# A change to a kernel

A Trainium2 kernel in raw Bass. Each change is traced through the code before it is run; then its result is given, and at the end why.

## The inputs

From the reference program:

~~~python
kernel_name = 'mk_metaformer_d1_conv_nchw512_c7bd1d'
~~~

The reference program's inputs, by name, type and shape:

~~~text
x: float32 [8, 512, 32, 32]
L0_conv_Wq: float32 [512, 512]
L0_conv_bq: float32 [512]
L0_conv_Wk: float32 [512, 512]
L0_conv_bk: float32 [512]
L0_conv_Wv: float32 [512, 512]
L0_conv_bv: float32 [512]
L0_conv_Wo: float32 [512, 512]
L0_conv_bo: float32 [512]
L0_ffn_Wa: float32 [3, 160, 160]
L0_ffn_ba: float32 [3, 160]
L0_ffn_Ws: float32 [3, 160, 160]
L0_ffn_bs: float32 [3, 160]
~~~

## The kernel

This version passes the check below. Parts that the changes do not touch are left out, as marked.

~~~python
from contextlib import ExitStack
import concourse.bass as bass
from concourse import mybir
ALU = mybir.AluOpType
ACT = mybir.ActivationFunctionType
AX = mybir.AxisListType
F32 = mybir.dt.float32
F32R = mybir.dt.float32r
P = 128
N_IMG, C, HW = 8, 512, 1024
HEADS = 8
D = C // HEADS
CT = C // P
ST = HW // P
NCH = HW // 512
STEPS = HEADS * ST
GE = 160
TAIL = GE - P
SEL = 112
NF = 32
ROUND = 12582912.0
QSCALE = 1.0 / 8.0
def f32(ap):
    return ap.bitcast(F32)
def build(nc, x, wqk, bqk, wv, wo, bv, bo_rep, w0, w0mask, w1, w2, ident_d, ramp_d, iota_d, out):
    ctx = ExitStack()
    with ctx:
        def sb(name, shape, dt=F32, c=ctx):
            return c.enter_context(nc.sbuf_tensor(name, shape, dt))
        def ps(name, shape, c, dt=F32):
            return c.enter_context(nc.psum_tensor(name, shape, dt))
        def sem(name):
            return ctx.enter_context(nc.semaphore(name))
        wqk_s = nc.dram_tensor("wqk_split", (HEADS, P, 2, CT * P), F32, kind="Internal").ap()
        wv_s = nc.dram_tensor("wv_split", (P, 2, CT * C), F32, kind="Internal").ap()
        wo_s = nc.dram_tensor("wo_split", (P, 2, CT * C), F32, kind="Internal").ap()
        ident = sb("ident", [P, P])
        b_qk = sb("b_qk", [P, HEADS])
        b_v = sb("b_v", [P, HEADS])
        bo_all = sb("bo_all", [P, C])
        ramp = sb("ramp", [P, 16])
        iota = sb("iota", [P, 16])
        W0 = sb("W0", [NF, 3, P], F32R)
        W1H = sb("W1H", [P, 3, 2 * P], F32R)
        W1L = sb("W1L", [P, 3, 2 * P], F32R)
        W2S = sb("W2S", [P, 2, P], F32R)
        OT = sb("OT", [P, CT, HW])
        names = """f_x b_wo f_wv f_wqk0 f_wqk1 f_tok f_copy f_stat f_var f_std f_norm f_back f_hi f_lo f_v f_vhi f_vlo
                   f_qk f_qk_hi f_qk_lo f_kdup0 f_kdup1
                   a_w0 a_w1 a_scores a_max a_exp a_recip a_norm a_tr a_hi a_lo a_pv a_obot a_o a_proj a_proj_out a_proj_hi
                   a_proj_lo a_qk
                   b_x0 b_x1 b_x2 b_x3 b_bias b_ohi b_olo b_y b_res b_tok b_copy b_stat b_var b_std b_sel b_scale b_vec b_feat
                   b_ft b_ftc b_l0 b_h1hi b_h1lo b_l1 b_h2hi b_h2lo b_l2 b_yf b_yt b_add b_back b_out b_store""".split()
        S = {n: sem(n) for n in names}
        nums = sorted(s.num for s in S.values())
        assert nums == list(range(nums[0], nums[0] + len(nums)))
        loaded = range(nums[0], nums[0] + 2)
# ... lines 58 to 60 left out
        XH = sb("XH", [P, CT, HW], F32R)
        WO = nc.alloc_sbuf_tensor_at("WO", [P, 2, CT, C], F32R, offset=at_XH)
        at_XL = nc.sbuf_base
        XL = sb("XL", [P, CT, HW], F32R)
        X = nc.alloc_sbuf_tensor_at("X", [P, CT, HW], F32, offset=at_XL)
        assert at_XH % 32 == 0 and at_XL - at_XH == CT * HW * 4
        at_VS = nc.sbuf_base
        VS = sb("VS", [P, ST, HEADS, 2 * D], F32R)
        T = {
# ... lines 70 to 73 left out
            "WQ": [sb(f"WQ{i}", [P, 2, CT, P], F32R) for i in range(2)],
            "OT": OT, "ident": ident, "b_qk": b_qk, "b_v": b_v, "bo_all": bo_all, "ramp": ramp, "iota": iota,
            "W0": W0, "W1H": W1H, "W1L": W1L, "W2S": W2S,
        }
# ... lines 78 to 91 left out
        with ExitStack() as pc:
# ... lines 93 to 102 left out
            w2r = sb("w2r", [P, 2, P - 4], F32, pc)
            small = [(b_v[D:P, :], bv), (bo_all[:, :], bo_rep), (b_qk[:, :], bqk), (ramp[:, :], ramp_d),
                     (iota[:, :], iota_d), (w0r[:, :], w0), (w0m[:, :], w0mask), (w1r[:, :], w1),
                     (w2r[:, :, :], w2)]
            raw_q = raw[:, :].rearrange("p (a b) -> p a b", b=P)[:, :, 0:D]
            WV = T["WV"]
            with nc.Block() as block:
                @block.sync
                def _(sp):
# ... lines 112 to 122 left out
                    sp.wait_ge(s_w_lo, 2)
                    for k, half in enumerate((hi, lo)):
                        sp.dma_start(wqk_s[:, :, k, :].rearrange("h p n -> p h n"),
                                     f32(half[:, :].rearrange("p (h n) -> p h n", h=HEADS))).then_inc(S["wqk_out"], 16)
                    sp.wait_ge(s_w_lo, 3)
                    for k in range(2):
# ... lines 129 to 132 left out
                def _(act):
                    act.wait_ge(s_v_in, 16)
                    act.activation(WV[0], rawv[:, :, :], ACT.Copy).then_inc(s_w_hi, 1)
                    act.wait_ge(s_scaled, 1)
                    act.activation(hi[:, :], raw[:, :], ACT.Copy).then_inc(s_w_hi, 1)
                    act.wait_ge(s_o_in, 16)
                    act.activation(WO[:, 0, :, :], rawo[:, :, :], ACT.Copy).then_inc(s_w_hi, 1)
                    act.wait_ge(s_small_in, 16 * len(small))
                    act.activation(w0h[:, :], w0r[:, :], ACT.Copy).then_inc(s_w_hi, 1)
                    act.activation(W1H[:, :, :].rearrange("p a b -> p (a b)"), w1r[:, :], ACT.Copy)\
                       .then_inc(s_w_hi, 1)
                    act.activation(W2S[:, :, 0:4], w2r[:, :, 0:4], ACT.Copy).then_inc(s_w_hi, 1)
                @block.vector
                def _(dve):
# ... lines 147 to 167 left out
                    dve.scalar_tensor_tensor(out=W0[:, :, :].rearrange("p a b -> p (a b)"), in0=f32(w0h[:, :]),
                                             scalar=w0m[:, 0:1], in1=w0l[:, :], op0=ALU.mult, op1=ALU.add)
            between(nc, "first", S, dram, T, None, 0)
        nc.all_engine_barrier(sems_to_clear=loaded)
# ... lines 172 to 179 left out
def between(nc, tag, S, dram, T, done, nxt):
    with ExitStack() as c:
        X1 = None
        if done is not None:
            X1 = c.enter_context(nc.sbuf_tensor(f"X1_{tag}", [P, CT, HW], F32))
        norms(nc, tag, S, dram, T, X1, done, nxt)
        network(nc, tag, S, dram, T, X1, done, nxt)
def qk_project(pe, bank, W, XH, XL, chunk, part=(0, 12)):
    passes = [(w, xx, k) for w, xx in ((0, XH), (1, XH), (0, XL)) for k in range(CT)]
    for n in range(*part):
        w, xx, k = passes[n]
        mm = pe.matmul(bank, W[:, w, k, :], xx[:, k, chunk * 512:(chunk + 1) * 512],
                       start=(n == 0), stop=(n == len(passes) - 1))
    return mm
def rstd_of(dve, s_done, s_std, std, r, tmp, nb, mean, eps_var, base):
    n = base
    def step(ins):
        nonlocal n
        ins.then_inc(s_done, 1)
        n += 1
        dve.wait_ge(s_done, n)
# ... lines 201 to 203 left out
    step(dve.tensor_tensor(tmp, tmp, eps_var, ALU.mult))
    step(dve.tensor_scalar(tmp, tmp, -0.5, 1.5, ALU.mult, ALU.add))
    step(dve.tensor_tensor(r, r, tmp, ALU.mult))
    step(dve.scalar_tensor_tensor(out=nb, in0=mean, scalar=-1.0, in1=r, op0=ALU.mult, op1=ALU.mult))
    return n
def norms(nc, tag, S, dram, T, X1, done, nxt):
    back, front = done is not None, nxt is not None
    with ExitStack() as c:
        def sb(name, shape, dt=F32):
            return c.enter_context(nc.sbuf_tensor(f"{name}_{tag}", shape, dt))
        def bank(name):
            return c.enter_context(nc.psum_tensor(f"{name}_{tag}", [P, 512], F32))
        OT, XH, XL, WO, X, ident = (T[k] for k in ("OT", "XH", "XL", "WO", "X", "ident"))
        if back:
            OH = sb("OH", [P, CT, HW], F32R)
            OL = sb("OL", [P, CT, HW], F32R)
        if front:
            XT = T["XT"]
# ... lines 222 to 234 left out
        def tokens(s, t):
            e = 2 * (s % CT) + s // CT
            return X[:, t, :].rearrange("p (m e) -> p e m", e=2 * CT)[:, e, :]
        @block.sync
        def _(sp):
            if back:
                for t in range(CT):
                    sp.dma_start(X1[:, t, :], dram["x"][done, :, t, :]).then_inc(S[f"b_x{t}"], 16)
            if front and back:
                for k in range(2):
                    sp.dma_start(f32(T["WV"][k].rearrange("p k n -> p (k n)")), dram["wv"][:, k, :])\
# ... lines 246 to 253 left out
        def _(pe):
            for o in order:
                n = int(o[1]) if o[1].isdigit() else 0
                if o[0] == "O":
                    t, half = divmod(n, NCH)
                    if n == 0:
                        pe.wait_ge(S["b_wo"], 32)
                    if half == 0:
                        pe.wait_ge(S["b_olo"], t + 1)
                    if n >= 2:
                        pe.wait_ge(S["b_res"], n - 1)
                    passes = [(z, w, k) for z, w in ((OH, 0), (OL, 0), (OH, 1)) for k in range(CT)]
                    for m, (z, w, k) in enumerate(passes):
                        rows = z[:, k, t * 2 * P:(t + 1) * 2 * P].rearrange("p (c two) -> p c two", two=2)[:, :, half]
                        mm = pe.matmul(po[n % 2][:, :], rows, WO[:, w, k, :], start=(m == 0), stop=(m == 11))
                    mm.then_inc(S["b_y"], 1)
                elif o[0] == "T":
                    if n == 0:
# ... lines 272 to 274 left out
                    for t in range(CT):
                        mm = pe.transpose(pt[n % 3][:, t * P:(t + 1) * P], tokens(n, t), ident[:, :])
                    mm.then_inc(S["f_tok"], 1)
                elif o[0] == "B":
                    pe.wait_ge(S["f_norm"], n + 1)
                    if n >= 3:
                        pe.wait_ge(S["f_lo"], n - 2)
                    for t in range(CT):
                        mm = pe.transpose(pt[n % 3][:, t * P:(t + 1) * P], XT[:, n, t * P:(t + 1) * P], ident[:, :])
                    mm.then_inc(S["f_back"], 1)
        @block.scalar
        def _(act):
            for o in order:
                n = int(o[1]) if o[1].isdigit() else 0
                bank_tile = pt[n % 3][:, :].rearrange("p (t n) -> p t n", t=CT)
                if o[0] == "H":
                    rows = slice(n * 2 * P, (n + 1) * 2 * P)
                    act.activation(OH[:, :, rows], OT[:, :, rows], ACT.Copy).then_inc(S["b_ohi"], 1)
                elif o[0] == "T":
                    act.wait_ge(S["f_tok"], n + 1)
# ... lines 295 to 298 left out
                elif o[0] == "B":
                    if n == 0 and not back:
                        act.wait_ge(S["wo_out"], 32)
                    act.wait_ge(S["f_back"], n + 1)
                    act.activation(XH[:, :, n * P:(n + 1) * P], bank_tile, ACT.Copy).then_inc(S["f_hi"], 1)
        @block.vector
        def _(dve):
            for o in order:
                n = int(o[1]) if o[1].isdigit() else 0
                if o[0] == "H":
                    rows = slice(n * 2 * P, (n + 1) * 2 * P)
                    dve.wait_ge(S["b_ohi"], n + 1)
                    dve.tensor_tensor(OL[:, :, rows], OT[:, :, rows], f32(OH[:, :, rows]), ALU.subtract)\
                       .then_inc(S["b_olo"], 1)
                elif o[0] == "O":
                    t, half = divmod(n, NCH)
                    xs = X1[:, t, half * 512:(half + 1) * 512]
                    dve.wait_ge(S["b_y"], n + 1)
                    dve.wait_ge(S["b_bias"], n + 1)
                    dve.tensor_tensor(xs, po[n % 2][:, :], xs, ALU.add).then_inc(S["b_res"], 1)
                elif o[0] == "T":
                    dve.wait_ge(S["f_copy"], n + 1)
                    dve.bn_stats(stats[:, n, :], XT[:, n, :]).then_inc(S["f_stat"], 1)
                elif o == "LN":
# ... lines 323 to 325 left out
                    dve.wait_ge(S["f_stat"], 2 * ST)
                    dve.tensor_scalar(ev[:, :], mv[:, :, 1], 1e-6, None, ALU.add).then_inc(S["f_var"], 1)
                    rstd_of(dve, S["f_var"], S["f_std"], std[:, :], r[:, :], tmp[:, :], nb[:, :],
                            mv[:, :, 0], ev[:, :], 1)
                elif o[0] == "B":
                    dve.wait_ge(S["f_hi"], n + 1)
                    cs = slice(n * P, (n + 1) * P)
                    dve.tensor_tensor(XL[:, :, cs], pt[n % 3][:, :].rearrange("p (t n) -> p t n", t=CT),
                                      f32(XH[:, :, cs]), ALU.subtract).then_inc(S["f_lo"], 1)
        @block.gpsimd
        def _(pool):
            if back:
                for t in range(CT):
                    pool.wait_ge(S[f"b_x{t}"], 16)
                    for half in range(NCH):
                        xs = X1[:, t, half * 512:(half + 1) * 512]
                        pool.tensor_tensor(xs, xs, T["bo_all"][:, :], ALU.add).then_inc(S["b_bias"], 1)
            if front:
                pool.wait_ge(S["f_var"], 7)
                for s in range(ST):
                    pool.tensor_scalar(XT[:, s, :], XT[:, s, :], r[:, s:s + 1], nb[:, s:s + 1], ALU.mult, ALU.add)\
                        .then_inc(S["f_norm"], 1)
def network(nc, tag, S, dram, T, X1, done, nxt):
    back, front = done is not None, nxt is not None
    with ExitStack() as c:
        def sb(name, shape, dt=F32):
            return c.enter_context(nc.sbuf_tensor(f"{name}_{tag}", shape, dt))
        def bank(name):
            return c.enter_context(nc.psum_tensor(f"{name}_{tag}", [P, 512], F32))
        XH, XL, VS, QS, WQ = (T[k] for k in ("XH", "XL", "VS", "QS", "WQ"))
        KH, KL = ([z[:, i, :] for z in T["KHL"]] for i in range(2))
        ident, b_qk, W0, W1H, W1L, W2S = (T[k] for k in ("ident", "b_qk", "W0", "W1H", "W1L", "W2S"))
        WV = T["WV"]
        if back:
            XN = sb("XN", [P, ST, SEL])
# ... lines 361 to 375 left out
            XNR = sb("XNR", [P, ST, 2], F32R)
            XNL = sb("XNL", [P, ST, 2])
            G = sb("G", [P, ST, 2, 5])
            F = sb("F", [P, ST, 2, NF])
            FT = sb("FT", [NF, 2 * HW], F32R)
# ... lines 381 to 384 left out
            YF = sb("YF", [8, 2 * HW])
            Y8 = sb("Y8", [P, 2 * ST, 8])
            Y4 = sb("Y4", [P, 2 * ST, 4])
            YS = sb("YS", [P, ST, 2, 2])
            YR = sb("YR", [P, ST, 2])
            EQ = sb("EQ", [P, ST, 2, 16])
            CY = sb("CY", [P, ST])
# ... lines 392 to 395 left out
        NQ = 4
# ... lines 397 to 402 left out
        def tile(s):
            return X1[:, :, s * P:(s + 1) * P]
        projected = [o for o in order if o[0] in "VQ"]
        @block.sync
        def _(sp):
# ... lines 408 to 414 left out
            if back:
                for n in range(NCH):
                    sp.wait_ge(S["b_out"], 4 * (n + 1))
                    cs = slice(n * 512, (n + 1) * 512)
                    sp.dma_start(dram["out"][done, :, :, cs], X1[:, :, cs]).then_inc(S["b_store"], 16)
                if not front:
                    sp.wait_ge(S["b_store"], 16 * NCH)
        @block.gpsimd
        def _(pool):
            if back:
                pool.wait_ge(S["b_sel"], 1)
                for s in range(ST):
                    pool.tensor_scalar(tile(s), tile(s), r1[:, s:s + 1], nb[:, s:s + 1], ALU.mult, ALU.add)\
                        .then_inc(S["b_scale"], 1)
        @block.tensor
        def _(pe):
            for o in order:
                n = int(o[1:])
                if o[0] in "VQ":
# ... lines 434 to 439 left out
                    if o[0] == "V":
                        if n == 0 and back:
                            pe.wait_ge(S["f_wv"], 32)
                        passes = [(z, w, k) for z, w in ((XH, 0), (XL, 0), (XH, 1)) for k in range(CT)]
                        for m, (z, w, k) in enumerate(passes):
                            mm = pe.matmul(pv[i % 2][:, :], z[:, k, n * P:(n + 1) * P], WV[w][:, k, :],
                                           start=(m == 0), stop=(m == len(passes) - 1))
                        mm.then_inc(S["f_v"], 1)
                    else:
                        h, chunk = divmod(n, NCH)
                        pe.wait_ge(S[f"f_wqk{h}"], 16)
                        qk_project(pe, pv[i % 2][:, :], WQ[h], XH, XL, chunk).then_inc(S["f_qk"], 1)
                elif o[0] == "T":
                    if n >= 2:
                        pe.wait_ge(S["b_copy"], n - 1)
                    for t in range(CT):
                        mm = pe.transpose(pa[n % 2][:, t * P:(t + 1) * P], X1[:, t, n * P:(n + 1) * P], ident[:, :])
                    mm.then_inc(S["b_tok"], 1)
                elif o[0] == "F":
                    if n == 0:
# ... lines 460 to 463 left out
                    for k in range(4):
                        nib, s = divmod(4 * n + k, ST)
                        mm = pe.transpose(pa[n % 2][0:NF, k * P:(k + 1) * P], F[:, s, nib, :], ident[:, :])
                    mm.then_inc(S["b_ft"], 1)
                elif o[0:2] == "L0":
                    q = int(o[2])
# ... lines 470 to 475 left out
                elif o[0:2] == "L1":
# ... lines 477 to 479 left out
                    for m in range(2):
# ... lines 481 to 483 left out
                        for k in range(3):
                            if m == 0:
                                pe.wait_ge(S["b_h1lo"], 3 * q + k + 1)
                            K = P if k < 2 else 2 * TAIL + 2
                            for w, hh in ((W1H, H1H), (W1L, H1H), (W1H, H1L)):
                                mm = pe.matmul(pa[m][:, :], w[0:K, k, m * P:(m + 1) * P], hh[q % 2][0:K, k, :],
                                               start=(i == 0), stop=(i == 8))
                                i += 1
                        mm.then_inc(S["b_l1"], 1)
                elif o[0:2] == "L2":
                    q = int(o[2])
# ... lines 495 to 497 left out
                    for m in range(2):
                        K = P if m == 0 else TAIL + 2
                        pe.matmul(py[:, :], W2S[0:K, m, :], H2H[0:K, m, :], start=(m == 0), stop=False)
                        mm = pe.matmul(py[:, :], W2S[0:K, m, :], H2L[0:K, m, :], start=False, stop=(m == 1))
                    mm.then_inc(S["b_l2"], 1)
                elif o[0] == "Y":
                    pe.wait_ge(S["b_yf"], NQ)
                    for j in range(2 * ST):
                        mm = pe.transpose(pa[0][:, 8 * j:8 * j + 8], YF[:, j * P:(j + 1) * P], ident[0:8, 0:8])
                    mm.then_inc(S["b_yt"], 1)
                elif o[0] == "R":
                    if n == 0:
# ... lines 510 to 512 left out
                    for t in range(CT):
                        mm = pe.transpose(pa[n % 2][:, t * P:(t + 1) * P], X1[:, t, n * P:(n + 1) * P], ident[:, :])
                    mm.then_inc(S["b_back"], 1)
        @block.scalar
        def _(act):
            for o in order:
# ... lines 519 to 524 left out
                elif o[0] == "Q":
                    h, chunk = divmod(n, NCH)
                    cs = slice(chunk * 512, (chunk + 1) * 512)
                    if n == 0 and not back:
                        act.wait_ge(S["wv_out"], 32)
                    act.wait_ge(S["f_qk"], n + 1)
                    act.activation(QS[h][0:D, cs], pv[i % 2][0:D, :], ACT.Identity, bias=b_qk[0:D, h:h + 1])
                    act.activation(KH[h][D:P, cs], pv[i % 2][D:P, :], ACT.Identity, bias=b_qk[D:P, h:h + 1])\
                       .then_inc(S["f_qk_hi"], 1)
                elif o[0] == "T":
# ... lines 535 to 544 left out
                elif o[0:2] == "L0":
                    q = int(o[2])
                    for m in range(3):
                        act.wait_ge(S["b_l0"], 3 * q + m + 1)
                        if q >= 2 and m == 0:
                            act.wait_ge(S["b_l1"], 2 * (q - 1))
                        act.activation(H1H[q % 2][:, m, :], ph[m][:, :], ACT.Relu).then_inc(S["b_h1hi"], 1)
                elif o[0:2] == "L1":
                    q = int(o[2])
                    for m in range(2):
                        act.wait_ge(S["b_l1"], 2 * q + m + 1)
                        if q >= 1 and m == 0:
                            act.wait_ge(S["b_l2"], q)
                        act.activation(H2H[:, m, :], pa[m][:, :], ACT.Relu).then_inc(S["b_h2hi"], 1)
# ... lines 559 to 567 left out
        def _(dve):
            if not back:
                dve.memset(T["OT"][:, 0, 0:1], 0.0).then_inc(S["b_store"], 16 * NCH)
            count = [0]
            def step(ins):
                ins.then_inc(S["b_vec"], 1)
                count[0] += 1
                dve.wait_ge(S["b_vec"], count[0])
            def rstd():
                dve.wait_ge(S["b_stat"], ST)
                for s in range(ST):
                    dve.bn_aggr(mv[:, s, :], stats[:, s, :]).then_inc(S["b_stat"], 1)
                dve.wait_ge(S["b_stat"], 2 * ST)
                dve.tensor_scalar(ev[:, :], mv[:, :, 1], 1e-5, None, ALU.add).then_inc(S["b_var"], 1)
                dve.memset(F[:, :, :, :], 0.0)
                dve.memset(G[:, :, :, :], 1.0)
                rstd_of(dve, S["b_var"], S["b_std"], std[:, :], r[:, :], tmp[:, :], nb[:, :],
                        mv[:, :, 0], ev[:, :], 1)
                step(dve.tensor_scalar(r1[:, :], r[:, :], 1.0, None, ALU.add))
            def select():
                for s in range(ST):
                    last = dve.tensor_scalar(XN[:, s, :], X1[:, 0, s * P:s * P + SEL], r[:, s:s + 1], nb[:, s:s + 1],
                                             ALU.mult, ALU.add)
                last.then_inc(S["b_sel"], 1)
                dve.wait_ge(S["b_sel"], 1)
            def nibbles():
                group = above[:, :, :].rearrange("p s (g k) -> p (s g) k", k=16)
                step(dve.tensor_scalar(above[:, :, :], XN[:, :, 16:80], 0.5, None, ALU.is_gt))
                step(dve.tensor_tensor(group, group, T["ramp"][:, :].unsqueeze(1).to_broadcast([P, ST * 4, 16]),
                                       ALU.mult))
                flat = idx[:, :, :, :].rearrange("p s a b -> p (s a b)")
                step(dve.tensor_reduce(flat, group, AX.X, ALU.max))
                step(dve.tensor_scalar(tmp16[:, :], flat, -1.0, 16.0, ALU.mult, ALU.add))
                step(dve.scalar_tensor_tensor(out=flat, in0=flat, scalar=0.5, in1=tmp16[:, :],
                                              op0=ALU.is_gt, op1=ALU.mult))
            def features():
# ... lines 604 to 606 left out
                dve.tensor_copy(XNR[:, :, :], XN[:, :, 105:107])
                step(dve.tensor_scalar(mtmp[:, :, 1], cmp3[:, :, 1], -1.0, 1.0, ALU.mult, ALU.add))
                step(dve.tensor_tensor(mask[:, :, 1], mtmp[:, :, 0], mtmp[:, :, 1], ALU.mult))
                dve.tensor_tensor(active[:, :], mask[:, :, 0], mask[:, :, 1], ALU.add)
                dve.tensor_tensor(XNL[:, :, :], XN[:, :, 105:107], f32(XNR[:, :, :]), ALU.subtract)
                for nib in range(2):
# ... lines 613 to 625 left out
            def results():
                dve.wait_ge(S["b_yt"], 1)
                step(dve.tensor_copy(Y8[:, :, :].rearrange("p j k -> p (j k)"), pa[0][:, 0:16 * ST]))
                step(dve.tensor_tensor(Y4[:, :, :], Y8[:, :, 0:4], Y8[:, :, 4:8], ALU.add))
                for nib in range(2):
                    for v in range(2):
# ... lines 632 to 634 left out
                for nib in range(2):
                    y = Y4[:, nib * ST:(nib + 1) * ST, :].rearrange("p s (v e) -> p s v e", e=2)
                    last = dve.tensor_tensor(YS[:, :, nib, :], y[:, :, :, 0], y[:, :, :, 1], ALU.add)
                step(last)
                step(dve.tensor_scalar(YR[:, :, :], YS[:, :, :, 0], -1.0, 16.0, ALU.max, ALU.min))
                step(dve.tensor_scalar(YR[:, :, :], YR[:, :, :], ROUND, None, ALU.add))
                step(dve.tensor_scalar(YR[:, :, :], YR[:, :, :], ROUND, None, ALU.subtract))
                step(dve.tensor_scalar(YR[:, :, :], YR[:, :, :], 0.0, 15.0, ALU.max, ALU.min))
                step(dve.scalar_tensor_tensor(out=YR[:, :, :], in0=YR[:, :, :], scalar=1.0,
                                              in1=active[:, :].unsqueeze(2).to_broadcast([P, ST, 2]),
                                              op0=ALU.add, op1=ALU.mult))
                step(dve.tensor_scalar(YR[:, :, :], YR[:, :, :], -1.0, None, ALU.add))
                dve.tensor_scalar(CY[:, :], YS[:, :, 1, 1], 0.5, None, ALU.is_gt)
                for nib in range(2):
# ... lines 649 to 653 left out
                dve.scalar_tensor_tensor(out=wide[:, :, 0:32], in0=EQ[:, :, :, :].rearrange("p s n k -> p s (n k)"),
                                         scalar=2.0, in1=wide[:, :, 0:32], op0=ALU.mult, op1=ALU.add)
                dve.tensor_tensor(wide[:, :, 32], wide[:, :, 32], CY[:, :], ALU.add).then_inc(S["b_add"], 1)
            for o in order:
                n = int(o[1:])
# ... lines 659 to 663 left out
                elif o[0] == "Q":
                    h, chunk = divmod(n, NCH)
                    dve.wait_ge(S["f_qk_hi"], n + 1)
                    split_qk(dve, pv[i % 2], QS[h], KH[h], KL[h], b_qk[:, h:h + 1], chunk)\
# ... lines 668 to 672 left out
                    rstd()
                elif o == "S1":
                    select()
                elif o == "S2":
                    nibbles()
                elif o == "S3":
                    features()
                elif o == "S4":
                    results()
                elif o[0:2] == "L0":
                    q = int(o[2])
                    for m in range(3):
                        dve.wait_ge(S["b_h1hi"], 3 * q + m + 1)
                        dve.scalar_tensor_tensor(out=H1L[q % 2][:, m, :], in0=ph[m][:, :], scalar=0.0,
                                                 in1=f32(H1H[q % 2][:, m, :]), op0=ALU.max, op1=ALU.subtract)\
                           .then_inc(S["b_h1lo"], 1)
                elif o[0:2] == "L1":
                    q = int(o[2])
                    for m in range(2):
                        dve.wait_ge(S["b_h2hi"], 2 * q + m + 1)
                        dve.scalar_tensor_tensor(out=H2L[:, m, :], in0=pa[m][:, :], scalar=0.0,
                                                 in1=f32(H2H[:, m, :]), op0=ALU.max, op1=ALU.subtract)\
                           .then_inc(S["b_h2lo"], 1)
def split_qk(dve, bank, QSb, KHb, KLb, bias, n):
    cs = slice(n * 512, (n + 1) * 512)
    dve.scalar_tensor_tensor(out=QSb[D:P, cs], in0=bank[0:D, :], scalar=bias[0:D, :], in1=f32(QSb[0:D, cs]),
                             op0=ALU.add, op1=ALU.subtract)
    return dve.scalar_tensor_tensor(out=KLb[D:P, cs], in0=bank[D:P, :], scalar=bias[D:P, :],
                                    in1=f32(KHb[D:P, cs]), op0=ALU.add, op1=ALU.subtract)
def attention(nc, tag, S, dram, T, nxt):
    with ExitStack() as c:
        def sb(name, shape, dt=F32):
            return c.enter_context(nc.sbuf_tensor(f"{name}_{tag}", shape, dt))
        XH, XL, VS, QS, WQ = (T[k] for k in ("XH", "XL", "VS", "QS", "WQ"))
        KH, KL = ([z[:, i, :] for z in T["KHL"]] for i in range(2))
        ident, b_qk, b_v, OT = (T[k] for k in ("ident", "b_qk", "b_v", "OT"))
        PH = [sb(f"PH{i}", [P, ST, 512], F32R) for i in (1, 0)][::-1]
        PL = [sb(f"PL{i}", [P, ST, 512], F32R) for i in range(2)]
        PR = [sb(f"PR{i}", [P, HW]) for i in range(2)]
        OB = [sb(f"OB{i}", [D, 512]) for i in range(2)]
        QK = sb("QK", [P, 512])
        HL = sb("HL", [P, 2, 512], F32R)
        nmax = sb("nmax", [P, STEPS])
        rsum = sb("rsum", [P, STEPS])
        rinv = sb("rinv", [P, STEPS])
        pS = [c.enter_context(nc.psum_tensor(f"pS{i}_{tag}", [P, HW], F32)) for i in range(2)]
        pT = [c.enter_context(nc.psum_tensor(f"pT{i}_{tag}", [P, 512], F32)) for i in range(2)]
        pJ = c.enter_context(nc.psum_tensor(f"pJ_{tag}", [P, 512], F32))
        pO = c.enter_context(nc.psum_tensor(f"pO_{tag}", [P, 512], F32))
        block = c.enter_context(nc.Block())
        def projection(g):
            head, r = (g + 6) // ST + 1, (g + 6) % ST
            if head <= 2:
                return (2, 1, 4 * (g - 1), 4 * g) if 1 <= g <= 3 else None
            return (head, r // 4) + ((0, 2), (2, 5), (5, 10), (10, 12))[r % 4] if head < HEADS else None
        def copying(g):
            head, r = (g + 2) // ST + 1, (g + 2) % ST
            if head <= 2:
                return (2, g // 4) if g in (0, 4) else None
            return (head, r // 4) if r % 4 == 0 and head < HEADS else None
        def splitting(g):
            return {0: (2, 0), 8: (2, 1)}.get(g) if g < 14 else copying(g)
        @block.sync
        def _(sp):
            def weights(h):
                sp.dma_start(f32(WQ[h % 2][:, :, :, :].rearrange("p a k n -> p a (k n)")), dram["wqk"][h])\
                  .then_inc(S[f"a_w{h % 2}"], 16)
            for h in range(2, HEADS):
                sp.wait_ge(S["a_scores"], ST * (h - 1))
                for n in range(NCH):
                    cs = slice(n * 512, (n + 1) * 512)
                    sp.wait_ge(S["a_proj_lo"], NCH * (h - 2) + n + 1)
                    for half in range(2):
                        ps = slice(half * D, (half + 1) * D)
                        sp.dma_start(f32(QS[h % 2][ps, cs]), f32(HL[0:D, half, :])).then_inc(S["a_qk"], 16)
                        sp.dma_start(f32(T["KHL"][h % 2][ps, :, cs]), f32(HL[D:P, :, :])).then_inc(S["a_qk"], 16)
                if h + 2 < HEADS:
# ... lines 750 to 756 left out
                    sp.dma_start(T["X"][:, t, :], dram["x"][nxt, :, t, :]).then_inc(S["f_x"], 16)
            sp.wait_ge(S["a_qk"], 64 * NCH * (HEADS - 2))
        @block.tensor
        def _(pe):
            def scores(g):
                h, t = divmod(g, ST)
                if t == 0 and h < 2:
                    pe.wait_ge(S[f"f_kdup{h}"], 16)
                if t == 0 and h >= 2:
                    pe.wait_ge(S["a_qk"], 64 * NCH * (h - 1))
                if g >= 2:
                    pe.wait_ge(S["a_exp"], g - 1)
                q = QS[h % 2][:, t * P:(t + 1) * P]
                for n in range(NCH):
                    cs = slice(n * 512, (n + 1) * 512)
                    pe.matmul(pS[g % 2][:, cs], q, KH[h % 2][:, cs], start=True, stop=False)
                    mm = pe.matmul(pS[g % 2][:, cs], q, KL[h % 2][:, cs], start=False, stop=True)
                mm.then_inc(S["a_scores"], 1)
            def turn(g):
                pe.wait_ge(S["a_norm"], g + 1)
                for half in range(2):
                    if g >= 1:
                        pe.wait_ge(S["a_lo"], 2 * (g - 1) + half + 1)
                    for k in range(4):
                        kb = 4 * half + k
                        mm = pe.transpose(pT[half][:, k * P:(k + 1) * P], PR[g % 2][:, kb * P:(kb + 1) * P],
                                          ident[:, :])
                    mm.then_inc(S["a_tr"], 1)
            def project(h, chunk, *part):
                if part[0] == 0:
                    pe.wait_ge(S[f"a_w{h % 2}"], 16 * (h // 2))
                    if 2 * (h - 2) + chunk > 0:
                        pe.wait_ge(S["a_proj_out"], 2 * (h - 2) + chunk)
                mm = qk_project(pe, pJ[:, :], WQ[h % 2], XH, XL, chunk, part)
                if part[1] == 12:
                    mm.then_inc(S["a_proj"], 1)
            def values(ck, part):
                h = ck // 2
                if part[0] == 0:
                    pe.wait_ge(S["a_lo"], 8 * (ck + 1))
                    if ck >= 1:
                        pe.wait_ge(S["a_o"], ck)
                for kb in range(*part):
                    v = VS[:, kb, h, :]
                    pe.matmul(pO[:, :], v, PH[ck % 2][:, kb, :], start=(kb == 0), stop=False)
                    mm = pe.matmul(pO[:, :], v, PL[ck % 2][:, kb, :], start=False, stop=(kb == ST - 1))
                if part[1] == ST:
                    mm.then_inc(S["a_pv"], 1)
            scores(0)
            scores(1)
            project(2, 0, 0, 12)
            for g in range(STEPS + 4):
                if g + 2 < STEPS:
                    scores(g + 2)
                if g >= 4 and g % 4 > 0:
                    values(g // 4 - 1, ((0, 3), (3, 6), (6, 8))[g % 4 - 1])
                if g < STEPS:
                    turn(g)
                if projection(g):
                    project(*projection(g))
        @block.scalar
        def _(act):
            def exp(g):
                act.wait_ge(S["a_max"], g + 1)
                if g >= 2:
                    act.wait_ge(S["a_tr"], 2 * (g - 1))
                act.activation(PR[g % 2][:, :], pS[g % 2][:, :], ACT.Exp, bias=nmax[:, g:g + 1],
                               accum_out=rsum[:, g:g + 1]).then_inc(S["a_exp"], 1)
            exp(0)
            for g in range(STEPS + 5):
                if g + 1 < STEPS:
                    exp(g + 1)
                if g >= 8 and g % 4 == 0:
                    ck = g // 4 - 2
                    act.wait_ge(S["a_pv"], ck + 1)
                    if ck >= 2:
                        act.wait_ge(S["a_o"], ck - 1)
                    act.activation(OB[ck % 2][:, :], pO[D:P, :], ACT.Identity,
                                   bias=b_v[D:P, ck // 2:ck // 2 + 1]).then_inc(S["a_obot"], 1)
                if copying(g):
                    h, n = copying(g)
                    i = NCH * (h - 2) + n
                    act.wait_ge(S["a_proj"], i + 1)
                    if i > 0:
                        act.wait_ge(S["a_proj_lo"], i)
                    act.activation(QK[:, :], pJ[:, :], ACT.Identity, bias=b_qk[:, h:h + 1])\
                       .then_inc(S["a_proj_out"], 1)
                if g < STEPS:
                    ck = g // 4
                    if ck >= 2:
                        act.wait_ge(S["a_pv"], ck - 1)
                    elif g == 4:
                        act.wait_ge(S["b_store"], 16 * NCH)
                    for half in range(2):
                        act.wait_ge(S["a_tr"], 2 * g + half + 1)
                        act.activation(PH[ck % 2][:, 4 * half:4 * half + 4, (g % 4) * P:(g % 4 + 1) * P],
                                       pT[half][:, :].rearrange("p (k n) -> p k n", k=4), ACT.Copy)\
                           .then_inc(S["a_hi"], 1)
                if splitting(g):
                    h, n = splitting(g)
                    i = NCH * (h - 2) + n
                    act.wait_ge(S["a_proj_out"], i + 1)
                    if i > 0:
                        act.wait_ge(S["a_qk"], 64 * i)
                    act.activation(HL[:, 0, :], QK[:, :], ACT.Copy).then_inc(S["a_proj_hi"], 1)
        @block.vector
        def _(dve):
            def rowmax(g):
                dve.wait_ge(S["a_scores"], g + 1)
                dve.tensor_reduce(nmax[:, g:g + 1], pS[g % 2][:, :], AX.X, ALU.max, negate=True)\
                   .then_inc(S["a_max"], 1)
            def recip(g):
                dve.wait_ge(S["a_exp"], g + 1)
                dve.reciprocal(rinv[:, g:g + 1], rsum[:, g:g + 1]).then_inc(S["a_recip"], 1)
            rowmax(0)
            rowmax(1)
            recip(0)
            for g in range(STEPS + 5):
                if g + 2 < STEPS:
                    rowmax(g + 2)
                if g + 1 < STEPS:
                    recip(g + 1)
                if g >= 8 and g % 4 == 0:
                    ck = g // 4 - 2
                    hh, n = divmod(ck, 2)
                    dve.wait_ge(S["a_obot"], ck + 1)
                    dve.tensor_tensor(OT[n * D:(n + 1) * D, :, hh * P:(hh + 1) * P],
                                      pO[0:D, :].rearrange("d (j m) -> d j m", j=CT),
                                      OB[ck % 2][:, :].rearrange("d (j m) -> d j m", j=CT), ALU.add).then_inc(S["a_o"], 1)
                if g < STEPS:
                    ck = g // 4
                    for half in range(2):
                        ks = slice(4 * half, 4 * half + 4)
                        qs = slice((g % 4) * P, (g % 4 + 1) * P)
                        dve.wait_ge(S["a_hi"], 2 * g + half + 1)
                        dve.tensor_tensor(PL[ck % 2][:, ks, qs], pT[half][:, :].rearrange("p (k n) -> p k n", k=4),
                                          f32(PH[ck % 2][:, ks, qs]), ALU.subtract).then_inc(S["a_lo"], 1)
        @block.gpsimd
        def _(pool):
            for g in range(STEPS):
                pool.wait_ge(S["a_recip"], g + 1)
                pool.tensor_scalar(PR[g % 2][:, :], PR[g % 2][:, :], rinv[:, g:g + 1], 1.0, ALU.mult, ALU.mult)\
                    .then_inc(S["a_norm"], 1)
                if g >= 1 and splitting(g - 1):
                    h, n = splitting(g - 1)
                    i = NCH * (h - 2) + n
                    pool.wait_ge(S["a_proj_hi"], i + 1)
                    pool.tensor_tensor(HL[:, 1, :], QK[:, :], f32(HL[:, 0, :]), ALU.subtract)\
                        .then_inc(S["a_proj_lo"], 1)
def kernel(x, L0_conv_Wq, L0_conv_bq, L0_conv_Wk, L0_conv_bk, L0_conv_Wv, L0_conv_bv, L0_conv_Wo, L0_conv_bo,
           L0_ffn_Wa, L0_ffn_ba, L0_ffn_Ws, L0_ffn_bs):
    import numpy as np
    import concourse.bacc as bacc
    from concourse.bass_utils import run_bass_kernel_spmd
    f = np.float32
    x, wq, bq, wk, bk, wv, bv, wo, bo, wa, ba, ws, bs = [
        np.asarray(a) for a in (x, L0_conv_Wq, L0_conv_bq, L0_conv_Wk, L0_conv_bk, L0_conv_Wv, L0_conv_bv,
                                L0_conv_Wo, L0_conv_bo, L0_ffn_Wa, L0_ffn_ba, L0_ffn_Ws, L0_ffn_bs)]
    def by_channel(w):
        return w.T.reshape(CT, P, -1).transpose(1, 0, 2)
    q4, k4 = (by_channel(w).reshape(P, CT, HEADS, D).transpose(0, 2, 1, 3) for w in (wq, wk))
    wqk = np.concatenate([q4, k4], axis=3).reshape(P, -1)
    bqk = np.concatenate([bq.reshape(HEADS, D).T, bk.reshape(HEADS, D).T], axis=0)
    w0 = np.zeros((NF, 3, P), f)
    for net, (w, b) in enumerate(((wa, ba), (ws, bs))):
        cols = [w[0][:, i] for i in (0, 1, 35, 36)] + [b[0]]
        rows = [(5 * net + i, i) for i in range(5)] + [(10 + 5 * net + i, i) for i in range(5)]
        rows += [(20 + 2 * net + i, 2 + i) for i in range(2)] + [(24 + 2 * net + i, 2 + i) for i in range(2)]
        for row, i in rows:
            w0[row, net, :] = cols[i][0:P]
# ... lines 927 to 944 left out
    arrays = {
# ... lines 946 to 957 left out
        "ramp": np.tile(np.arange(16, 0, -1, dtype=f)[None, :], (P, 1)),
        "iota": np.tile(np.arange(16, dtype=f)[None, :], (P, 1)),
    }
    arrays = {"in_" + k: np.ascontiguousarray(v) for k, v in arrays.items()}
    nc = bacc.Bacc("TRN2", target_bir_lowering=False, num_devices=1)
    aps = [nc.dram_tensor(k, v.shape, mybir.dt.from_np(v.dtype), kind="ExternalInput").ap()
           for k, v in arrays.items()]
    out = nc.dram_tensor("out_0", (N_IMG, C, HW), F32, kind="ExternalOutput").ap()
# ... lines 966 to 969 left out
~~~

## The check

Each version is built for the chip and then run in the instruction-level simulator with its race detector on. The run must end, and the outputs must be finite and agree with the reference within bounds. A version can fail by a data race, a semaphore race, a deadlock, NaN or inf, wrong values, a read of memory that it has not written, or a refusal by the build. The simulator fills memory that was never written with NaN and refuses most reads of bytes that still belong to an earlier tile.

## Change 1, to the kernel above

~~~diff
--- before.py
+++ after.py
@@ -18,6 +18,7 @@
 TAIL = GE - P
 SEL = 112
 NF = 32
+GQ = 256
 ROUND = 12582912.0
 QSCALE = 1.0 / 8.0
 def f32(ap):
@@ -706,10 +707,10 @@
         XH, XL, VS, QS, WQ = (T[k] for k in ("XH", "XL", "VS", "QS", "WQ"))
         KH, KL = ([z[:, i, :] for z in T["KHL"]] for i in range(2))
         ident, b_qk, b_v, OT = (T[k] for k in ("ident", "b_qk", "b_v", "OT"))
-        PH = [sb(f"PH{i}", [P, ST, 512], F32R) for i in (1, 0)][::-1]
-        PL = [sb(f"PL{i}", [P, ST, 512], F32R) for i in range(2)]
+        PH = [sb(f"PH{i}", [P, ST, GQ], F32R) for i in (1, 0)][::-1]
+        PL = [sb(f"PL{i}", [P, ST, GQ], F32R) for i in range(2)]
         PR = [sb(f"PR{i}", [P, HW]) for i in range(2)]
-        OB = [sb(f"OB{i}", [D, 512]) for i in range(2)]
+        OB = [sb(f"OB{i}", [D, GQ]) for i in range(2)]
         QK = sb("QK", [P, 512])
         HL = sb("HL", [P, 2, 512], F32R)
         nmax = sb("nmax", [P, STEPS])
@@ -791,25 +792,25 @@
                 if part[1] == 12:
                     mm.then_inc(S["a_proj"], 1)
             def values(ck, part):
-                h = ck // 2
-                if part[0] == 0:
-                    pe.wait_ge(S["a_lo"], 8 * (ck + 1))
-                    if ck >= 1:
-                        pe.wait_ge(S["a_o"], ck)
-                for kb in range(*part):
+                h, o = ck // 4, pO[:, (ck % 2) * GQ:(ck % 2 + 1) * GQ]
+                if part == 0:
+                    pe.wait_ge(S["a_lo"], 4 * (ck + 1))
+                    if ck >= 2:
+                        pe.wait_ge(S["a_o"], ck - 1)
+                for kb in range(4 * part, 4 * part + 4):
                     v = VS[:, kb, h, :]
-                    pe.matmul(pO[:, :], v, PH[ck % 2][:, kb, :], start=(kb == 0), stop=False)
-                    mm = pe.matmul(pO[:, :], v, PL[ck % 2][:, kb, :], start=False, stop=(kb == ST - 1))
-                if part[1] == ST:
+                    pe.matmul(o, v, PH[ck % 2][:, kb, :], start=(kb == 0), stop=False)
+                    mm = pe.matmul(o, v, PL[ck % 2][:, kb, :], start=False, stop=(kb == ST - 1))
+                if part == 1:
                     mm.then_inc(S["a_pv"], 1)
             scores(0)
             scores(1)
             project(2, 0, 0, 12)
-            for g in range(STEPS + 4):
+            for g in range(STEPS + 3):
                 if g + 2 < STEPS:
                     scores(g + 2)
-                if g >= 4 and g % 4 > 0:
-                    values(g // 4 - 1, ((0, 3), (3, 6), (6, 8))[g % 4 - 1])
+                if g >= 3:
+                    values((g - 3) // 2, (g - 3) % 2)
                 if g < STEPS:
                     turn(g)
                 if projection(g):
@@ -826,13 +827,13 @@
             for g in range(STEPS + 5):
                 if g + 1 < STEPS:
                     exp(g + 1)
-                if g >= 8 and g % 4 == 0:
-                    ck = g // 4 - 2
+                if g >= 5 and g % 2 == 1 and g <= STEPS + 3:
+                    ck = (g - 5) // 2
                     act.wait_ge(S["a_pv"], ck + 1)
                     if ck >= 2:
                         act.wait_ge(S["a_o"], ck - 1)
-                    act.activation(OB[ck % 2][:, :], pO[D:P, :], ACT.Identity,
-                                   bias=b_v[D:P, ck // 2:ck // 2 + 1]).then_inc(S["a_obot"], 1)
+                    act.activation(OB[ck % 2][:, :], pO[D:P, (ck % 2) * GQ:(ck % 2 + 1) * GQ], ACT.Identity,
+                                   bias=b_v[D:P, ck // 4:ck // 4 + 1]).then_inc(S["a_obot"], 1)
                 if copying(g):
                     h, n = copying(g)
                     i = NCH * (h - 2) + n
@@ -842,14 +843,14 @@
                     act.activation(QK[:, :], pJ[:, :], ACT.Identity, bias=b_qk[:, h:h + 1])\
                        .then_inc(S["a_proj_out"], 1)
                 if g < STEPS:
-                    ck = g // 4
+                    ck = g // 2
                     if ck >= 2:
                         act.wait_ge(S["a_pv"], ck - 1)
-                    elif g == 4:
+                    elif g == 0:
                         act.wait_ge(S["b_store"], 16 * NCH)
                     for half in range(2):
                         act.wait_ge(S["a_tr"], 2 * g + half + 1)
-                        act.activation(PH[ck % 2][:, 4 * half:4 * half + 4, (g % 4) * P:(g % 4 + 1) * P],
+                        act.activation(PH[ck % 2][:, 4 * half:4 * half + 4, (g % 2) * P:(g % 2 + 1) * P],
                                        pT[half][:, :].rearrange("p (k n) -> p k n", k=4), ACT.Copy)\
                            .then_inc(S["a_hi"], 1)
                 if splitting(g):
@@ -876,18 +877,18 @@
                     rowmax(g + 2)
                 if g + 1 < STEPS:
                     recip(g + 1)
-                if g >= 8 and g % 4 == 0:
-                    ck = g // 4 - 2
-                    hh, n = divmod(ck, 2)
+                if g >= 5 and g % 2 == 1 and g <= STEPS + 3:
+                    ck = (g - 5) // 2
+                    hh, n, j = ck // 4, ck // 2 % 2, 2 * (ck % 2)
                     dve.wait_ge(S["a_obot"], ck + 1)
-                    dve.tensor_tensor(OT[n * D:(n + 1) * D, :, hh * P:(hh + 1) * P],
-                                      pO[0:D, :].rearrange("d (j m) -> d j m", j=CT),
-                                      OB[ck % 2][:, :].rearrange("d (j m) -> d j m", j=CT), ALU.add).then_inc(S["a_o"], 1)
+                    dve.tensor_tensor(OT[n * D:(n + 1) * D, j:j + 2, hh * P:(hh + 1) * P],
+                                      pO[0:D, (ck % 2) * GQ:(ck % 2 + 1) * GQ].rearrange("d (j m) -> d j m", j=2),
+                                      OB[ck % 2][:, :].rearrange("d (j m) -> d j m", j=2), ALU.add).then_inc(S["a_o"], 1)
                 if g < STEPS:
-                    ck = g // 4
+                    ck = g // 2
                     for half in range(2):
                         ks = slice(4 * half, 4 * half + 4)
-                        qs = slice((g % 4) * P, (g % 4 + 1) * P)
+                        qs = slice((g % 2) * P, (g % 2 + 1) * P)
                         dve.wait_ge(S["a_hi"], 2 * g + half + 1)
                         dve.tensor_tensor(PL[ck % 2][:, ks, qs], pT[half][:, :].rearrange("p (k n) -> p k n", k=4),
                                           f32(PH[ck % 2][:, ks, qs]), ALU.subtract).then_inc(S["a_lo"], 1)
~~~

### Trace

1. Diff, in order.
   - `GQ = 256`: a new constant.
   - `PH`, `PL`, `OB`: free size 512 becomes 256. PH and PL go from 16 KiB to 8 KiB each per partition, OB from 2 KiB to 1 KiB.
   - PE `values`: 32 chunks of 256 queries. `o` is a column half of `pO`. Waits are `a_lo >= 4*(ck+1)` and `a_o >= ck-1`, in two parts of 4 key blocks.
   - PE loop: `STEPS + 3` trips, with values called from g=3.
   - ACT evacuation: odd g from 5 to 67, reads a half of `pO[D:P]`, bias column `ck // 4`.
   - ACT PH copy: `ck = g // 2`, `b_store` wait moved from g=4 to g=0.
   - DVE evacuation: same odd g, writes `OT[..., j:j+2, ...]`.
   - DVE PL: `ck = g // 2`, slots of 128 inside 256.

2. Trip counts. STEPS = 64. The PE's last trip is g=66: (66-3)//2 = 31, part 1. Its first is g=3: chunk 0, part 0. The ACT and DVE loops run to g=68 and evacuate at g=5 (ck 0) through g=67 (ck 31). That is 32 chunks of 256, equal to 64 steps of 128. The counts match.

3. Index mapping. For ck=5: head 1, n = 5//2%2 = 0, j = 2. The queries are g=10 and 11, that is t=2 and 3 of head 1, or queries 256..511. The old code put query j*128+m of half n at `OT[n*D.., j, hh*P+m]`; j=2 and 3 with n=0 agree. For ck=31: head 7, n=1, j=2, queries 768..1023. Bias column 31//4 = 7. `values` reads `VS[:, kb, h, :]` with h = ck//4. Shapes: DVE out [64,2,128], pO view [64,2,128], OB view [64,2,128]. Values are right if the accesses are ordered.

4. Do the PH and PL slots get reused too early? ACT at g=4 (ck=2) waits `a_pv >= 1`, so values(0) is done before PH[0] is overwritten. At g=62 (ck=31) it waits `a_pv >= 30`, so chunk 29, the previous user of PH[1], is done. PL is written only after `a_hi` of the same half, which ACT raises after that wait. PE reads after `a_lo >= 4*(ck+1)`: chunk 0 needs 4 increments, from g=0 and 1 with two each. Closed.

5. Does PH now overlay the X1 bytes still being stored? X1 is CT*HW*4 = 16 KiB, the first tensor opened in `between`. In attention the list opens PH1 first and then PH0. Before, PH1 alone was 16 KiB and was first written at g=4, where the `b_store` wait stood. Now PH1 and PH0 together take those 16 KiB, and PH0 is first written at g=0. ACT waits `b_store` at g=0 ahead of its first PH write, because `ck >= 2` is false and `elif g == 0` is true. PL starts past 16 KiB. When there is no back half, the memset raises `b_store` by 16*NCH. Closed.

6. Is there a cycle of waits? PE at g=2ck+3 needs `a_lo` of step 2ck+1, whose turn was issued two trips earlier, and `a_o >= ck-1`, which is chunk ck-2 evacuated by DVE in trip 2ck+1. ACT trip 2ck+5 needs `a_pv >= ck+1`, raised by PE in trip 2ck+4, before that trip's turn. PE trip 2ck+4 issues scores(2ck+6), needing `a_exp >= 2ck+5`, that is exp(2ck+4) in ACT trip 2ck+3. All point backwards. At the end, ACT g=67 needs `a_pv >= 32`, from PE g=66. No deadlock.

7. OB reuse: ACT for ck waits `a_o >= ck-1`, so the DVE read of chunk ck-2 is done. Closed.

8. Accumulation bits. `pO` is [P,512] fp32, 2 KiB, exactly one bank. `start=(kb == 0)` on one half clears the bits of the whole bank, as the Trainium skill's PSUM page states. Groups run one after the other on PE: values(ck-1,1) in trip 2ck+2 closes chunk ck-1 before values(ck,0) in trip 2ck+3. Only bits are cleared, so finished data in the other half stays. The result is not harmed this way.

9. The two halves share a bank. Is a PE write to one half ordered against reads of the other? Take ck=1: PE in trip g=5 issues `pe.matmul(o, ...)` on columns 256..511. Its own waits are `a_lo >= 8` and no `a_o` wait at all, since `ck >= 2` is false. Chunk 0 is evacuated in ACT trip g=5 from `pO[D:P, 0:256]` after `a_pv >= 1`, and in DVE trip g=5 from `pO[0:D, 0:256]` after `a_obot >= 1`.

10. Could another wait order them? Before values(1,0), PE in trip 5 has waited `a_exp >= 6` in scores(7), which is exp(5), issued in ACT trip 4. The ACT read of chunk 0 comes in trip 5 after exp(6), whose increment is number 7. Turn(4) waits `a_norm >= 5` and `a_lo` up to 8, from steps 0..3. None of these follows ACT trip 5 or DVE trip 5. In the other direction, ACT has waited `a_pv >= 1`, raised in PE trip 4, and, in exp(6), `a_tr >= 10`, raised by turn(4) in the same PE trip. So nothing orders the reads of chunk 0 with the matmuls of chunk 1.

11. A middle trip: ck=16, PE g=35 waits `a_o >= 15`, meaning chunks 0..14. Chunk 15 is read by ACT and DVE in their trips 35, and PE's `a_exp >= 36` covers exp(35) from ACT trip 34. Again unordered. For ck=31 the last start is at g=65 with `a_o >= 30`, and chunk 30 is read in trip 65. The pattern repeats for every chunk but the first.

12. Does that matter when the columns are disjoint? V is 2*D = 128 columns wide, so the matmul writes all 128 partitions, four quadrants. ACT reads partitions 64..127 and DVE 0..63. The Trainium skill's PSUM page says that a PE write and a ScalarE or VectorE read of one bank and quadrant at once collide, even on disjoint columns, and that guarding goes by bank and quadrant. The old `a_o >= ck` wait gave that guard; `ck-1` drops it.

13. ACT against DVE on the bank: DVE's read of chunk ck-1 precedes its `a_lo` for the same trip. ACT's read of chunk ck comes two trips later, after an `a_tr` whose turn needed that `a_lo`. Ordered.

14. Weighing. Indices, counts, slot reuse, the X1 overlay and liveness all close. What stays open is the `pO` bank: matmuls of chunk ck against the ACT and DVE reads of chunk ck-1, first at g=5. Bytes never overlap, so values would look right if only bytes were compared; that is the remaining doubt. The missing order holds in the wait graph, so a bank-level race report is the forecast.

Verdict before the run: it fails with a data race (chance of passing: 14 in 100).

### Result

The version failed with a data race.

~~~text
PsumBankConflict: PSUM bank conflict (core 0): Activation READ(pO_loop) and the earlier PE WRITE(pO_loop) both use PSUM bank 7, partitions 64-95, and nothing orders them: the earlier instruction is PE instruction #328 and engine Activation is only synchronized with PE instructions through #316.
Prior Instruction I-866 :  PE Matmult out=[dt.float32@pO_loop_set+256:[[512, 128], [1, 256]]] in=[dt.float32r@PL1_loop_set+768:[[2048, 128], [1, 256]], dt.float32r@VS_set+3072:[[8192, 128], [1, 128]]] start_tensor_calc=False stop_tensor_calc=False tile_size=(128, 128) tile_position=(0, 0) 
Current Instruction I-2542 : ACT Activation wait:S[a_pv]>=1 out=[dt.float32@OB0_loop_set:[[256, 64], [1, 256]]] in=[dt.float32@pO_loop_set+32768:[[512, 64], [1, 256]], dt.float32@b_v_set+512:[[8, 64], [1, 1]], 1, 0] func=ActivationFunctionType.Identity  update:S[a_obot]++1
~~~

## Trying a fix

Steps 9 to 12 found it. The message names PE instruction #328, a chunk 1 matmul writing `pO_loop` from column 256, against the Activation read of chunk 0 in bank 7, partitions 64-95. With all eight banks allocated, `values` has to wait for `a_o >= ck` again.

~~~diff
--- before.py
+++ after.py
@@ -796,6 +796,6 @@
                 if part == 0:
                     pe.wait_ge(S["a_lo"], 4 * (ck + 1))
-                    if ck >= 2:
-                        pe.wait_ge(S["a_o"], ck - 1)
+                    if ck >= 1:
+                        pe.wait_ge(S["a_o"], ck)
                 for kb in range(4 * part, 4 * part + 4):
                     v = VS[:, kb, h, :]
~~~

DVE raises `a_o` after its own read and after `a_obot`, so the wait covers both readers. The risk is a deadlock: PE trip 2ck+3 now waits for ACT and DVE trip 2ck+3. Their evacuation needs `a_pv >= ck` from PE trip 2ck+2, and `rowmax(2ck+5)` needs scores issued before `values`. No cycle appears. Left-out lines might still hide an overlay fault, since PR and its neighbours moved down. Chance of passing: 90 in 100.

The patched version passed the check.

The run confirms that waiting for `a_o >= ck` from chunk 1 on removes the report, that no deadlock follows, and that no overlay fault shows in the check. The patched version was not run on a chip. The patch cures the fault. It gives up the overlap of one chunk's matmuls with the evacuation of the chunk before, which the weaker wait had let through. The chunks of 256 and the smaller buffers stay.

## Why change 1 failed

The deciding rule is on the Trainium skill's PSUM page: conflicts go by bank and 32-partition quadrant, even at disjoint columns. The original kernel was protected by `pe.wait_ge(S["a_o"], ck)`.

A chip would be harmed where the accesses overlap in time: that page reports `PSUM_COLLISION`, status 1004 and mostly wrong data for colliding readers.

The trace in hindsight. The forecast was right. Steps 9, 10 and 12 decided it and hold. The result settles step 14's doubt about whether only bytes are compared.

Step 13 is false at the tail: "DVE's read of chunk ck-1 precedes its `a_lo` for the same trip". For ck=31 that read is in trip 65, where `g < STEPS` fails and no `a_lo` is raised. For ck=30, trip 63 raises it, but there is no turn(64) to carry it to ACT. Those two pairs are unordered in the failing version, yet harmless: DVE reads partitions 0 to 63, ACT 64 to 127, different quadrants. In the patched version PE's wait for `a_o >= ck` ahead of `values(ck, 0)` orders them through `a_pv`.

Step 5's claim that attention's PH overlays X1 rests partly on left-out lines.

To carry over. When one PSUM bank is split into column halves for double buffering, check that every matmul into one half is ordered, before or after, against each ScalarE and VectorE read of the other half in the same quadrants, because disjoint columns do not separate them.
